# A change to a kernel

A Trainium2 kernel in raw Bass. Each change is traced through the code before it is run; then its result is given, and at the end why.

## The inputs

From the reference program:

~~~python
kernel_name = 'mk_prb_d1_jaxref_r4_e43d69'
_drawn_inputs = setup_inputs
def setup_inputs(seed: int=0):
    np.random.seed(seed)
    _w = jnp.asarray
    def _L0_attn_setup():
        import jax, jax.numpy as jnp
        import numpy as np
        import math
        D_MODEL = 256
        NUM_HEADS = 16
        D_HEAD = D_MODEL // NUM_HEADS
        N_FREQ = D_HEAD // 2 + 1
        COMPRESSION_RATIO = 0.5
        def _spectral_filter(t, mask):
            tf = jnp.fft.rfft(t, axis=-1)
            tf = tf * mask
            return jnp.fft.irfft(tf, n=t.shape[-1], axis=-1).astype(t.dtype)
        key = jax.random.key(seed)
        k_x, k_qkv, k_out, k_b, k_m = jax.random.split(key, 5)
        B, S = (2, 512)
        x = jax.random.normal(k_x, (B, S, D_MODEL), dtype=jnp.float32)
        w_qkv = jax.random.normal(k_qkv, (D_MODEL, 3 * D_MODEL), dtype=jnp.float32) / math.sqrt(D_MODEL)
        w_out = jax.random.normal(k_out, (D_MODEL, D_MODEL), dtype=jnp.float32) / math.sqrt(D_MODEL)
        b_out = jax.random.normal(k_b, (D_MODEL,), dtype=jnp.float32) * 0.01
        init_logit = math.log(COMPRESSION_RATIO / (1.0 - COMPRESSION_RATIO))
        mask_logits = init_logit + 0.1 * jax.random.normal(k_m, (N_FREQ,), dtype=jnp.float32)
        return {'x': x, 'w_qkv': w_qkv, 'w_out': w_out, 'b_out': b_out, 'mask_logits': mask_logits}
    _L0_attn_in = _L0_attn_setup()
    def _L0_ffn_setup():
        import jax, jax.numpy as jnp
        import numpy as np
        import math
        BETA = 0.9
        THRESHOLD = 1.0
        NUM_STEPS = 5
        ALPHA = 2.0
        @jax.custom_vjp
        def spike_fn(u):
            return (u > 0).astype(u.dtype)
        def _spike_fwd(u):
            return (spike_fn(u), u)
        def _spike_bwd(u, g):
            s = jnp.pi / 2.0 * ALPHA * u
            return (g * (ALPHA / 2.0) / (1.0 + s * s),)
        spike_fn.defvjp(_spike_fwd, _spike_bwd)
        key = jax.random.key(seed)
        k1, k2, k3 = jax.random.split(key, 3)
        n_embd = 256
        x = jax.random.normal(k1, (4, 512, n_embd), dtype=jnp.float32)
        W_fc = jax.random.normal(k2, (4 * n_embd, n_embd), dtype=jnp.float32) / math.sqrt(n_embd)
        W_proj = jax.random.normal(k3, (n_embd, 4 * n_embd), dtype=jnp.float32) / math.sqrt(4 * n_embd)
        return {'x': x, 'W_fc': W_fc, 'W_proj': W_proj}
    _L0_ffn_in = _L0_ffn_setup()
    _d = {'L0_attn_x': _L0_attn_in['x'], 'L0_attn_w_qkv': _L0_attn_in['w_qkv'], 'L0_attn_w_out': _L0_attn_in['w_out'], 'L0_attn_b_out': _L0_attn_in['b_out'], 'L0_attn_mask_logits': _L0_attn_in['mask_logits'], 'L0_ffn_W_fc': _L0_ffn_in['W_fc'], 'L0_ffn_W_proj': _L0_ffn_in['W_proj']}
    _x0 = _d['L0_attn_x']
    _d['L0_attn_x'] = jax.random.normal(jax.random.fold_in(jax.random.key(seed), 1), (2, 2048, 256), dtype=_x0.dtype)
    del _x0
    return _d
def setup_inputs(seed=0):
    import zlib
    import numpy as np
    out = dict(_drawn_inputs(seed))
    spreads = {}
    factors = {'L0_attn_b_out': 7.009, 'L0_attn_mask_logits': 35.705}
    for name, (base, spread) in spreads.items():
        noise = np.random.default_rng([zlib.crc32(name.encode()), seed]).standard_normal(out[name].shape)
        drawn = base * np.exp(spread * noise) if base else spread * noise
        out[name] = jnp.asarray(drawn.astype(out[name].dtype))
    for name, factor in factors.items():
        out[name] = (out[name] * factor).astype(out[name].dtype)
    return out
~~~

## The kernel

This version passes the check below. Parts that the changes do not touch are left out, as marked.

~~~python
from contextlib import ExitStack
import numpy as np
import concourse.bass as bass
from concourse import mybir
P = 128
B, S, D = 2, 2048, 256
H, DH = 16, 16
F = 4 * D
NF = DH // 2 + 1
TOK = B * S
KC = D // P
NT = TOK // P
TB = S // P
BLK = 512
NB = TOK // BLK
KT = BLK // P
QB = 2 * H * DH // P
FC = F // P
HALF = S // 2
ROWS = 4 * DH + 2
UNITS = 2 * TB
STEPS = 2 * TB
LEAD = 8
FIRST_MAX = 2 * (UNITS - LEAD)
LAG = 2
FIRST = 6
PS = 4
QK_BANKS = 2
AHEAD = [0, 4, 8, 8]
USES = 5
STACK = 6 * 16
SIDE = 4 * DH
SPIKES = 5
BETA = 0.9
EPS = 1e-5
SCALE = float(DH) ** -0.5
# ... lines 37 to 39 left out
ALU = mybir.AluOpType
ACT = mybir.ActivationFunctionType
AX = mybir.AxisListType.X
def build(nc, x, wqk, wv, wout, bout, logits, wfc, wproj, basis, eye, out):
    with ExitStack() as ctx:
        def sb(name, shape, dt=F32):
            return ctx.enter_context(nc.sbuf_tensor(name, shape, dt))
        def sem(name):
            return ctx.enter_context(nc.semaphore(name))
        qk_dram = nc.dram_tensor("qk_scratch", [2, H, 2, DH, TOK], F32, kind="Internal").ap()
        zero_dram = nc.dram_tensor("zero_scratch", [2, S], F32, kind="Internal").ap()
        xnT = sb("xnT", [P, KC, TOK])
        v_all = sb("v_all", [P, NT, D])
        attn = sb("attn", [P, NT, D])
        counts = sb("counts", [P, NT, D], BF16)
        qst = [sb(f"qst{i}", [ROWS, S], F32R) for i in range(2)]
        kst = [sb(f"kst{i}", [ROWS, S], F32R) for i in range(2)]
        qup = sb("qup", [P, S], F32R)
        kup = [sb(f"kup{i}", [P, HALF], F32R) for i in range(2)]
        probs = sb("probs", [P, PS, HALF])
# ... lines 60 to 62 left out
        wout_sb = sb("wout_sb", [P, KC, D])
        bout_sb = sb("bout_sb", [P, D])
        ident = sb("ident", [P, P])
        relu_sb = sb("relu_sb", [P, FC, P])
        hid_sb = sb("hid_sb", [P, FC, P])
        y_sb = sb("y_sb", [P, D])
        lif = sb("lif", [P, 7, D])
        o_sb = sb("o_sb", [P, 2, TB // 2, 32])
        pmax = sb("pmax", [P, TB, 4])
        nmax = sb("nmax", [P, 8])
        shift = sb("shift", [P, 16])
        shiftT = sb("shiftT", [16, P])
        rden = sb("rden", [P, TB // 2])
        stats = sb("stats", [P, KT, 6])
        meanvar = sb("meanvar", [P, KT, 2])
        rstd = sb("rstd", [P, 5, KT])
        carrier = sb("carrier", [P, 2])
        filt = sb("filt", [P, 3, NF])
        x_in = attn[:, 0:2 * KT, :].rearrange("p (b k) d -> p b k d", b=2)
        x_norm = attn[:, 2 * KT:4 * KT, :].rearrange("p (b k) d -> p b k d", b=2)
        xb = probs[:, 0:2, :].rearrange("p b (c t) -> p b c t", c=KC)
        hilo = [t.rearrange("p (c t) -> p c t", c=2) for t in
                (probs[:, 2, :], probs[:, 3, :], relu_sb[:, :, :].rearrange("p f t -> p (f t)"),
                 hid_sb[:, :, :].rearrange("p f t -> p (f t)"))]
        early = counts[:, :, :].bitcast(F32).rearrange("p a b -> p (a b)")
        basis_sb = early[:, 0:NF * P].rearrange("p (f e) -> p f e", f=NF)
# ... lines 89 to 92 left out
        at += KC * QB * P
        wv_sb = early[:, at:at + KC * D].rearrange("p (c e) -> p c e", c=KC)
        at += KC * D
        filter_sb = early[:, at:at + P]
        assert at + 2 * P <= NT * D // 2
        filter_acc = [filter_sb, early[:, at + P:at + 2 * P]]
        x_end = [t[:, :, :].rearrange("p f t -> p (f t)").rearrange("p (k d) -> p k d", k=KT)
                 for t in (relu_sb, hid_sb)]
        attn_end = v_all[:, 0:2 * KT, :].rearrange("p (b k) d -> p b k d", b=2)
        attnT_end = v_all[:, 2 * KT:4 * KT, :].rearrange("p (b k) d -> p b (k d)", b=2)
        out_end = v_all[:, 4 * KT:6 * KT, :].rearrange("p (b k) d -> p b k d", b=2)
        ring = ctx.enter_context(nc.psum_tensor("ring", [P, 3, HALF], F32))
        banks = ctx.enter_context(nc.psum_tensor("banks", [P, 2, BLK], F32))
        po, misc = banks[:, 0, :], banks[:, 1, :]
        even_slot, max_slot, odd_slot = (ring[:, k, :] for k in range(3))
        end_slot = [even_slot, odd_slot]
        def score_slot(g):
            return ring[:, (4 * (g // 2) + g % 2) % 3, :]
        def unit_slot(g):
            return ring[:, (4 * (g // 2) + 2 + g % 2) % 3, :]
        mx = max_slot.rearrange("p (c e) -> p c e", c=2)
        proj_end = [max_slot.rearrange("p (k d) -> p k d", k=KT),
                    banks[:, :, :].rearrange("p b (c d) -> p (b c) d", c=2)]
        ident_in = sem("ident_in")
        logits_in = sem("logits_in")
        const_in = sem("const_in")
        late_in = sem("late_in")
        preset = sem("preset")
        zero_out = sem("zero_out")
# ... lines 122 to 150 left out
        pv_done = sem("pv_done")
        vst_ready = sem("vst_ready")
        po_taken = sem("po_taken")
        misc_full = sem("misc_full")
        misc_taken = sem("misc_taken")
        den_ready = sem("den_ready")
        normalised = sem("normalised")
        squared = sem("squared")
        lif_step = sem("lif_step")
        lif_done = sem("lif_done")
        end_x = [sem(f"end_x{i}") for i in range(2)]
        end_staged = sem("end_staged")
        end_spikes = sem("end_spikes")
        end_tr = sem("end_tr")
        end_trT = sem("end_trT")
        end_proj = sem("end_proj")
        end_base = sem("end_base")
        end_sum = sem("end_sum")
        end_out = [sem(f"end_out{i}") for i in range(2)]
        x_blocks = x.rearrange("b (n k p) d -> (b n) p k d", k=KT, p=P)
        out_blocks = out.rearrange("b (n k p) d -> (b n) p k d", k=KT, p=P)
        def use(i, k):
            return USES * i + 3 + k
        SHIFT_1, DOWN, SHIFT_0, UP_A, UP_B = range(USES)
        shift_out = misc[0:16, 3 * P:4 * P]
        def qk_psum(w):
            return banks[:, w % QK_BANKS, :]
        block = ctx.enter_context(nc.Block())
        @block.sync
        def _(sp):
            def load_x(t, p):
                sp.dma_start(x_in[:, p], x_blocks[t]).then_inc(x_landed[p], 16)
            load_x(0, 0)
            sp.dma_start(filt[:, 0, :], logits.partition_broadcast(P)).then_inc(logits_in, 16)
            sp.dma_start(ident[:], eye).then_inc(ident_in, 16)
            sp.dma_start(basis_sb, basis).then_inc(const_in, 16)
            sp.dma_start(wqk_raw, wqk).then_inc(const_in, 16)
# ... lines 188 to 194 left out
            def store_block(t):
                for w in range(QB):
                    g = w % 2
                    sp.wait_ge(lo_done, QB * t + w + 1 + QK_BANKS)
                    for part in range(2):
                        dst = qk_dram[w // 2, g * 8:(g + 1) * 8, part, :, bass.ds(t * BLK, BLK)]
                        sp.dma_start(dst, hilo[w][:, part, :]).then_inc(stored[w], 16)
            def load_stack(h, b):
                tok = slice(b * S, (b + 1) * S)
                for part in range(2):
                    for dup in range(2):
                        r = (2 * part + dup) * DH
                        sp.dma_start(qst[b][r:r + DH, :].bitcast(F32), qk_dram[0, h, part, :, tok]).then_inc(stack_in[b], 16)
                for dup in range(2):
                    r = dup * 2 * DH
                    src = qk_dram[1, h, :, :, tok].rearrange("r d t -> (r d) t")
                    sp.dma_start(kst[b][r:r + 2 * DH, :].bitcast(F32), src).then_inc(stack_in[b], 16)
            def load_upper_keys(h, b):
                for dup in range(2):
                    r = SIDE + dup * 2 * DH
                    src = qk_dram[1, h, :, :, b * S:(b + 1) * S].rearrange("r d (u c e) -> (r d) u c e", u=2, c=2)
                    sp.dma_start(kup[b][r:r + 2 * DH, :].rearrange("p (u e) -> p u e", u=2).bitcast(F32),
                                 src[:, :, 1, :]).then_inc(kup_in[b], 16)
            def load_upper_queries(h, b, half):
                cols = slice(half * HALF, (half + 1) * HALF)
                for part in range(2):
                    for dup in range(2):
                        r = SIDE + (2 * part + dup) * DH
                        src = qk_dram[0, h, part, :, b * S + half * HALF:b * S + (half + 1) * HALF]
                        sp.dma_start(qup[r:r + DH, cols].bitcast(F32), src).then_inc(qup_in[half], 16)
            def store_shift(n, b, half):
                sp.wait_ge(misc_taken, n[1] + 1)
                for r in range(2):
                    dst = qst[b][4 * DH + r:4 * DH + r + 1, half * HALF:(half + 1) * HALF]
                    sp.dma_start(dst.bitcast(F32), shiftT[8 * r:8 * r + 8, :]).then_inc(shift_in, 16)
            def next_x(t, p):
                sp.wait_ge(ln_done, t + 1)
                load_x(t + 2, p)
            with sp.Fori(0, NB // 4) as n:
                for p in range(2):
                    next_x(2 * n + p, p)
                    store_block(2 * n + p)
            for t in range(NB // 2, NB):
# ... lines 238 to 248 left out
                if t == NB // 2:
                    sp.dma_start(wfc_sb[:], wfc.rearrange("(c p) e -> p c e", p=P)).then_inc(late_in, 16)
                if t == NB // 2 + 1:
                    sp.dma_start(wproj_sb[:], wproj.rearrange("(c p) e -> p c e", p=P)).then_inc(late_in, 16)
                if t == NB // 2 + 2:
                    sp.dma_start(wout_sb[:], wout.rearrange("(c p) e -> p c e", p=P)).then_inc(late_in, 16)
                    sp.dma_start(bout_sb[:], bout.partition_broadcast(P)).then_inc(late_in, 16)
            store_shift((0, 0), 0, 0)
            for w in range(QB):
                sp.wait_ge(stored[w], 32 * (NB + 1))
            def head(h, b, last=False):
                i = 2 * h + b
                if not last:
                    sp.wait_ge(exp_done, STEPS * i + 2)
                    load_stack(h + b, 1 - b)
                    load_upper_keys(h + b, 1 - b)
                    load_upper_queries(h + b, 1 - b, 0)
                store_shift((None, use(i, SHIFT_1)), b, 1)
                if not last:
                    sp.wait_ge(mx_ready, FIRST_MAX + STEPS * i + LEAD)
                    load_upper_queries(h + b, 1 - b, 1)
                    store_shift((None, use(i, SHIFT_0)), 1 - b, 0)
            for h in range(H - 1):
                for b in range(B):
                    head(h, b)
            head(H - 1, 0)
            head(H - 1, 1, last=True)
            def end_load(t, p):
                sp.dma_start(x_end[p], x_blocks[t]).then_inc(end_x[p], 16)
            sp.wait_ge(misc_full, use(NT - 1, DOWN) + 1)
            end_load(0, 0)
            end_load(1, 1)
            def end_store(t, p):
                sp.wait_ge(end_sum, t + 3)
                sp.dma_start(out_blocks[t], out_end[:, p]).then_inc(end_out[p], 16)
            with sp.Fori(0, NB // 2 - 1) as n:
                for p in range(2):
                    t = 2 * n + p
                    sp.wait_ge(end_spikes, t + 1)
                    end_load(t + 2, p)
                    end_store(t, p)
            for t in range(NB - 2, NB):
                end_store(t, t % 2)
            for p in range(2):
                sp.wait_ge(end_out[p], 16 * (NB // 2 + 1))
        @block.gpsimd
        def _(pool):
            pool.memset(probs[0:1, 3, :], 0.0).then_inc(preset, 1)
            pool.wait_ge(preset, 1)
            pool.memset(lif[:, 4, :], 0.0).then_inc(preset, 1)
            for i in range(2):
# ... lines 300 to 307 left out
            pool.sem_inc(lo_done, QK_BANKS)
            pool.sem_inc(mx_taken, 2)
            pool.sem_inc(exp_done, 2)
            pool.sem_inc(pv_done, PS)
            for w in range(QB):
                pool.sem_inc(stored[w], 32)
            for s in range(2):
                pool.sem_inc(end_out[s], 16)
            pool.sem_inc(squared, 2)
            for free in (v_taken, lif_done):
                pool.sem_inc(free, 1)
            for free in (end_tr, end_trT, end_proj, end_sum):
                pool.sem_inc(free, 2)
            with pool.Fori(0, NB // 2) as n:
                for p in range(2):
                    t = 2 * n + p
                    pool.wait_ge(xb_ready, t + 1)
                    pool.tensor_copy(xnT[:, :, bass.ds(t * BLK, BLK)], xb[:, p]).then_inc(xnt_copied, 1)
            def stage_v(h, b, after):
                pool.wait_ge(pv_done, after)
                pool.tensor_copy(vst[b][:, :, 0:DH],
                                 v_all[:, b * TB:(b + 1) * TB, bass.ds(h * DH, DH)]).then_inc(vst_ready, 1)
            pool.wait_ge(v_taken, NB + 1)
            stage_v(0, 0, PS)
            mem, decayed, upd, acc, zeros, *spks = (lif[:, k, :] for k in range(7))
            LIF_LINKS = 4 * (SPIKES - 1) + 2
            def square(tile, part, k):
                c = slice(part * FC // 2, (part + 1) * FC // 2)
                pool.wait_ge(misc_taken, use(tile - 1, k) + 1)
                pool.tensor_tensor(hid_sb[:, c], relu_sb[:, c], relu_sb[:, c], ALU.mult).then_inc(squared, 1)
            square(0, 0, UP_A)
            def head(h, b, last=False):
                i = 2 * h + b
                if not last:
                    stage_v(h + b, 1 - b, STEPS * i + PS)
                square(i, 1, UP_B)
                n = LIF_LINKS * i
                pool.wait_ge(misc_taken, use(i, DOWN) + 1)
                pool.tensor_tensor(acc, zeros, zeros, ALU.add)
                pool.tensor_scalar(spks[0], y_sb[:], 1.0, None, ALU.is_gt)
                pool.tensor_scalar(decayed, y_sb[:], BETA, None, ALU.mult).then_inc(lif_step, 1)
                for step in range(1, SPIKES):
                    pool.wait_ge(lif_step, n + 1)
                    pool.tensor_tensor(upd, decayed, y_sb[:], ALU.add).then_inc(lif_step, 1)
                    pool.wait_ge(lif_step, n + 2)
                    pool.tensor_tensor(mem, upd, spks[(step + 1) % 2], ALU.subtract).then_inc(lif_step, 1)
                    pool.wait_ge(lif_step, n + 3)
                    pool.tensor_tensor(acc, acc, spks[(step + 1) % 2], ALU.add).then_inc(lif_step, 1)
                    pool.tensor_scalar(spks[step % 2], mem, 1.0, None, ALU.is_gt)
                    pool.tensor_scalar(decayed, mem, BETA, None, ALU.mult).then_inc(lif_step, 1)
                    n += 4
                pool.wait_ge(lif_step, n + 1)
                pool.tensor_tensor(acc, acc, spks[(SPIKES - 1) % 2], ALU.add).then_inc(lif_step, 1)
                pool.wait_ge(lif_step, n + 2)
                pool.tensor_tensor(carrier[:, 1:2], zeros[:, 0:1], zeros[:, 0:1], ALU.add)
                pool.tensor_copy(counts[:, bass.ds(i, 1), :].rearrange("p a d -> p (a d)"), acc).then_inc(lif_done, 1)
                if not last:
                    square(i + 1, 0, UP_A)
# ... lines 366 to 371 left out
        def _(act):
            act.wait_ge(logits_in, 16)
            act.activation(filt[:, 1, :], filt[:, 0, :], ACT.Exp, scale=-1.0).then_inc(filt_act, 1)
            def deviation(t):
                act.wait_ge(var_ready, t + 1)
                act.activation(rstd[:, 1, :], rstd[:, 0, :], ACT.Sqrt).then_inc(std_ready, 1)
            def take_transposed(t, p):
                act.wait_ge(tr_done, t + 1 + 2)
                act.wait_ge(xnt_copied, t + 1)
                act.activation(xb[:, p], even_slot.rearrange("p (c e) -> p c e", c=KC),
                               ACT.Copy).then_inc(xb_ready, 1)
            def take_high(t):
                for w in range(QB):
                    act.wait_ge(qk_ready, QB * t + w + 1)
                    act.wait_ge(stored[w], 32 * (t + 1))
                    act.activation(hilo[w][:, 0, :].bitcast(F32R), qk_psum(w), ACT.Copy).then_inc(hi_ready, 1)
            def take_v(t):
                act.wait_ge(v_ready, t + 1)
                act.activation(v_all[:, bass.ds(t * KT, KT), :], odd_slot.rearrange("p (k d) -> p k d", k=KT),
                               ACT.Copy).then_inc(v_taken, 1)
            def take_shift(u, landed):
                act.wait_ge(misc_full, u + 1)
                act.wait_ge(shift_in, 32 * landed)
                act.activation(shiftT[:, :].bitcast(F32R), shift_out, ACT.Copy).then_inc(misc_taken, 1)
# ... lines 396 to 417 left out
            def exponentials(g, s):
                act.wait_ge(score_ready, g + 1)
                act.wait_ge(pv_done, g + 1)
                act.activation(probs[:, s % PS, :], score_slot(g), ACT.Exp, scale=SCALE).then_inc(exp_done, 1)
# ... lines 422 to 426 left out
            def head(h, b, last=False):
                i = 2 * h + b
                for s in range(FIRST, STEPS + FIRST):
                    if s == 10:
                        take_up(i, 1, UP_B)
                    if s == 12:
                        take_shift(use(i, SHIFT_1), 2 * i + 1)
                    if s == 26:
                        act.wait_ge(misc_full, use(i, DOWN) + 1)
                        act.wait_ge(lif_done, i + 1)
                        act.activation(y_sb[:], misc[:, 0:D], ACT.Copy).then_inc(misc_taken, 1)
                    if s == 28 and not last:
                        take_shift(use(i, SHIFT_0), 2 * i + 2)
                    if s == 34 and not last:
                        take_up(i + 1, 0, UP_A)
                    if s < STEPS or not last:
                        exponentials(STEPS * i + s, s)
# ... lines 444 to 449 left out
                exponentials(s, s)
            for h in range(H - 1):
                for b in range(B):
                    head(h, b)
            head(H - 1, 0)
            head(H - 1, 1, last=True)
            with act.Fori(0, NB // 2) as n:
                for p in range(2):
                    t = 2 * n + p
                    act.wait_ge(end_tr, t + 3)
                    act.wait_ge(end_proj, t + 1)
                    act.activation(attnT_end[:, p], end_slot[p], ACT.Copy).then_inc(end_trT, 1)
        @block.tensor
        def _(pe):
            def transpose_block(t, p):
                pe.wait_ge(ln_done, t + 1)
                for c in range(KC):
                    for k in range(KT):
                        mm = pe.transpose(even_slot[:, c * BLK + k * P:c * BLK + (k + 1) * P],
                                          x_norm[:, p, k, c * P:(c + 1) * P], ident[:])
                mm.then_inc(tr_done, 1)
            def fold_filter():
                pe.wait_ge(const_in, 48)
                pe.wait_ge(filt_dve, NF + 2)
                for w in range(QB):
                    for c in range(KC):
                        mm = pe.matmul(odd_slot[:, c * BLK + w * P:c * BLK + (w + 1) * P],
                                       wqk_raw[:, w, c * P:(c + 1) * P], filter_acc[(NF - 1) % 2],
                                       start=True, stop=True)
                mm.then_inc(fold_done, 1)
            def first_max(n):
                tile, chunk, c = n // 4, n % 4, n % 2
# ... lines 482 to 507 left out
            def next_transpose(t, p):
                pe.wait_ge(xb_ready, t)
                transpose_block(t, p)
# ... lines 511 to 520 left out
            def first_shift():
                pe.wait_ge(shift_split, 1)
                pe.wait_ge(lo_done, QB * NB + QK_BANKS)
                pe.matmul(shift_out, shift[:], ident[:], start=True, stop=True).then_inc(misc_full, 1)
# ... lines 525 to 537 left out
            def transpose_shift(n, u):
                pe.wait_ge(shift_split, n + 1)
                pe.wait_ge(misc_taken, u)
                pe.matmul(shift_out, shift[:], ident[:], start=True, stop=True)
# ... lines 542 to 563 left out
            def taken(g):
                return FIRST_MAX + 2 + g + 1
# ... lines 566 to 615 left out
            def down(f):
                return pe.matmul(misc[:, 0:D], hid_sb[:, f, :], wproj_sb[:, f, :],
                                 start=(f == 0), stop=(f == FC - 1))
            def head(h, b, last=False):
                i = 2 * h + b
                def beside(s):
                    if s == 6:
                        up(i, 6)
                    if s == 8:
                        up(i, 7).then_inc(misc_full, 1)
                    if s == 10:
                        transpose_shift(2 * i + 1, use(i, SHIFT_1))
                        pe.wait_ge(squared, 2 * i + 3)
                        down(0).then_inc(misc_full, 1)
                    if s == 12:
                        pe.wait_ge(misc_taken, use(i, DOWN))
                        down(1)
                    if s in (14, 16):
                        down((s - 10) // 2)
                    if s == 18:
                        pe.wait_ge(squared, 2 * i + 4)
                        down(4)
                    if s in (20, 22):
                        down((s - 10) // 2)
                    if s == 24:
                        down(7).then_inc(misc_full, 1)
                    if last:
                        return
                    if s == 26:
                        transpose_shift(2 * i + 2, use(i, SHIFT_0))
                        up(i + 1, 0).then_inc(misc_full, 1)
                    if s == 28:
                        pe.wait_ge(misc_taken, use(i, UP_A))
                        up(i + 1, 1)
                    if s == 30:
                        up(i + 1, 2)
                    if s == 32:
                        up(i + 1, 3).then_inc(misc_full, 1)
                    if s == 34:
                        pe.wait_ge(misc_taken, use(i, UP_B))
                        up(i + 1, 4)
                    if s == 36:
                        up(i + 1, 5)
                for s in range(FIRST, STEPS + FIRST, 2):
                    pair(h, b, s, last, lambda: beside(s))
            for n in range(chunk, 2 * (UNITS - LEAD)):
                first_max(n)
            pe.wait_ge(v_taken, NB + 1)
            pe.wait_ge(late_in, 64)
            pe.wait_ge(xnt_copied, NB + 2)
            def first_up(s):
                if s == 0:
                    pe.wait_ge(misc_taken, use(-1, UP_A))
                    up(0, 0)
                    up(0, 1)
                if s == 2:
                    up(0, 2)
                    up(0, 3).then_inc(misc_full, 1)
                if s == 4:
                    pe.wait_ge(misc_taken, use(-1, UP_B))
                    up(0, 4)
                    up(0, 5)
            for s in range(0, FIRST, 2):
                pair(0, 0, s, beside=lambda: first_up(s))
            for h in range(H - 1):
                for b in range(B):
                    head(h, b)
            head(H - 1, 0)
            head(H - 1, 1, last=True)
            def end_transpose(t, p):
                pe.wait_ge(end_staged, t + 1)
                pe.wait_ge(end_trT, t + 1)
                for c in range(KC):
                    for k in range(KT):
                        mm = pe.transpose(end_slot[p][:, c * BLK + k * P:c * BLK + (k + 1) * P],
                                          attn_end[:, p, k, c * P:(c + 1) * P], ident[:])
                mm.then_inc(end_tr, 1)
            def end_project(t, p):
                pe.wait_ge(end_trT, t + 3)
                pe.wait_ge(end_sum, t + 1)
                for k in range(KT):
                    for c in range(KC):
                        mm = pe.matmul(proj_end[p][:, k, :],
                                       attnT_end[:, p, c * BLK + k * P:c * BLK + (k + 1) * P], wout_sb[:, c, :],
                                       start=(c == 0), stop=(c == KC - 1))
                mm.then_inc(end_proj, 1)
            end_transpose(0, 0)
            with pe.Fori(0, NB // 2 - 1) as n:
                for p in range(2):
                    t = 2 * n + p
                    end_transpose(t + 1, 1 - p)
                    end_project(t, p)
            end_transpose(NB - 1, 1)
            end_project(NB - 2, 0)
            end_project(NB - 1, 1)
        @block.vector
        def _(dve):
            LN_LINKS = 7
            def normalise(t, n, p):
                base = LN_LINKS * t
                dve.wait_ge(x_landed[p], 16 * (n + 1))
                for k in range(KT):
                    last = dve.bn_stats(stats[:, k, :], x_in[:, p, k, :])
                last.then_inc(ln_step, 1)
                dve.wait_ge(ln_step, base + 1)
                dve.memset(carrier[:, 0:1], 0.0)
                for k in range(KT):
                    last = dve.bn_aggr(meanvar[:, k, :], stats[:, k, :])
                last.then_inc(ln_step, 1)
                dve.wait_ge(ln_step, base + 2)
                dve.tensor_scalar(rstd[:, 0, :], meanvar[:, :, 1], EPS, None, ALU.add).then_inc(var_ready, 1)
                dve.wait_ge(std_ready, t + 1)
                dve.reciprocal(rstd[:, 2, :], rstd[:, 1, :]).then_inc(ln_step, 1)
                dve.wait_ge(ln_step, base + 3)
                dve.tensor_tensor(rstd[:, 3, :], rstd[:, 2, :], rstd[:, 2, :], ALU.mult).then_inc(ln_step, 1)
                dve.wait_ge(ln_step, base + 4)
                dve.tensor_tensor(rstd[:, 4, :], rstd[:, 3, :], rstd[:, 0, :], ALU.mult).then_inc(ln_step, 1)
                dve.wait_ge(ln_step, base + 5)
                dve.tensor_scalar(rstd[:, 3, :], rstd[:, 4, :], -0.5, 1.5, ALU.mult, ALU.add).then_inc(ln_step, 1)
                dve.wait_ge(ln_step, base + 6)
                dve.tensor_tensor(rstd[:, 4, :], rstd[:, 3, :], rstd[:, 2, :], ALU.mult).then_inc(ln_step, 1)
                dve.wait_ge(ln_step, base + 7)
                dve.wait_ge(tr_done, t + 1)
                for k in range(KT):
                    last = dve.tensor_scalar(x_norm[:, p, k, :], x_in[:, p, k, :], meanvar[:, k, 0:1],
                                             rstd[:, 4, k:k + 1], ALU.subtract, ALU.mult)
                last.then_inc(ln_done, 1)
            def build_filter():
                dve.wait_ge(filt_act, 1)
                dve.tensor_scalar(filt[:, 2, :], filt[:, 1, :], 1.0, None, ALU.add).then_inc(filt_dve, 1)
                dve.wait_ge(filt_dve, 1)
                dve.reciprocal(filt[:, 0, :], filt[:, 2, :]).then_inc(filt_dve, 1)
                dve.wait_ge(filt_dve, 2)
                dve.wait_ge(const_in, 48)
                for f in range(NF):
                    to, gate = filter_acc[f % 2], filt[:, 0, f:f + 1]
                    if f == 0:
                        dve.tensor_scalar(to, basis_sb[:, f, :], gate, None, ALU.mult).then_inc(filt_dve, 1)
                    else:
                        dve.wait_ge(filt_dve, f + 2)
                        dve.scalar_tensor_tensor(out=to, in0=basis_sb[:, f, :], scalar=gate, in1=filter_acc[1 - f % 2],
                                                 op0=ALU.mult, op1=ALU.add).then_inc(filt_dve, 1)
            def first_max(n):
                tile, chunk = n // 4, n % 4
                dve.wait_ge(mx_ready, n + 1)
                dve.tensor_reduce(pmax[:, tile, chunk:chunk + 1], mx[:, n % 2, :], AX, ALU.max).then_inc(mx_taken, 1)
            def unit_max(g, s):
                unit = (s - LEAD) % UNITS
                tile, first = unit // 2, 2 * (unit % 2)
                dve.wait_ge(mx_ready, FIRST_MAX + g + 1)
                dve.tensor_reduce(pmax[:, tile, first:first + 2],
                                  unit_slot(g).rearrange("p (c e) -> p c e", c=2), AX, ALU.max).then_inc(mx_taken, 1)
            def low_parts(t, n=None):
                for w in range(QB):
# ... lines 770 to 773 left out
                    dve.tensor_tensor(hilo[w][:, 1, :].bitcast(F32R), qk_psum(w), hilo[w][:, 0, :],
                                      ALU.subtract).then_inc(lo_done, 1)
            def split_shift(link, n, half, chunks=None):
                if link == 0:
                    dve.wait_ge(mx_taken, chunks + 2)
# ... lines 779 to 781 left out
                    dve.wait_ge(max_step, 2 * n + 1)
                    dve.tensor_copy(shift[:, 0:8].bitcast(F32R), nmax[:]).then_inc(max_step, 1)
                if link == 2:
                    dve.wait_ge(max_step, 2 * n + 2)
                    dve.tensor_tensor(shift[:, 8:16].bitcast(F32R), nmax[:], shift[:, 0:8],
                                      ALU.subtract).then_inc(shift_split, 1)
            normalise(0, 0, 0)
            build_filter()
            normalise(1, 0, 1)
            with dve.Fori(0, NB // 4) as n:
                for p in range(2):
                    t = 2 * n + p
                    low_parts(t)
# ... lines 795 to 808 left out
            for n in range(chunk, 2 * (UNITS - LEAD)):
                first_max(n)
            def take_output(h, b, half):
                n = 2 * (2 * h + b) + half
                dve.wait_ge(pv_done, (n + 1) * TB + PS)
                dve.transpose(o_sb[:, half, :, :].rearrange("p t e -> p (t e)"),
                              po[:, half * D:(half + 1) * D]).then_inc(po_taken, 1)
            def normalise_output(h, b, half):
                n = 2 * (2 * h + b) + half
                dve.wait_ge(po_taken, n + 1)
                dve.reciprocal(rden[:], o_sb[:, half, :, DH]).then_inc(den_ready, 1)
                dve.wait_ge(den_ready, n + 1)
                first = b * TB + half * (TB // 2)
                dve.tensor_tensor(attn[:, first:first + TB // 2, bass.ds(h * DH, DH)], o_sb[:, half, :, 0:DH],
                                  rden[:, :].rearrange("p (t a) -> p t a", a=1).broadcast_to([P, TB // 2, DH]),
                                  ALU.mult).then_inc(normalised, 1)
            for s in range(FIRST):
                unit_max(s, s)
            def head(h, b, last=False):
                i = 2 * h + b
                for s in range(FIRST, STEPS + FIRST):
                    g = STEPS * i + s
                    if s == TB + LAG:
                        take_output(h, b, 0)
                    if s == STEPS + LAG:
                        take_output(h, b, 1)
                    for half, start in ((1, LEAD), (0, LEAD + TB)):
                        if s == start and (half or not last):
                            for link in range(3):
                                split_shift(link, 2 * i + 2 - half, half, FIRST_MAX + g)
                    if s < LEAD or not last:
                        unit_max(g, s)
                    if s == TB + LAG:
                        normalise_output(h, b, 0)
                    if s == STEPS + LAG:
                        normalise_output(h, b, 1)
            for h in range(H - 1):
                for b in range(B):
                    head(h, b)
            head(H - 1, 0)
            head(H - 1, 1, last=True)
            def end_stage(t, p):
                dve.wait_ge(end_tr, t + 1)
                dve.tensor_copy(attn_end[:, p], attn[:, bass.ds(t * KT, KT), :]).then_inc(end_staged, 1)
            def end_base_of(t, n, p):
                dve.wait_ge(end_x[p], 16 * (n + 1))
                dve.wait_ge(end_out[p], 16 * n + 16)
                dve.scalar_tensor_tensor(out=out_end[:, p], in0=counts[:, bass.ds(t * KT, KT), :],
                                         scalar=1.0 / SPIKES, in1=x_end[p],
                                         op0=ALU.mult, op1=ALU.add).then_inc(end_spikes, 1)
                dve.wait_ge(end_spikes, t + 1)
                dve.tensor_tensor(out_end[:, p], out_end[:, p],
                                  bout_sb[:, :].rearrange("p (k d) -> p k d", k=1).broadcast_to([P, KT, D]),
                                  ALU.add).then_inc(end_base, 1)
            def end_add(t, p):
                dve.wait_ge(end_base, t + 1)
                dve.wait_ge(end_proj, t + 3)
                dve.tensor_tensor(out_end[:, p], proj_end[p], out_end[:, p], ALU.add).then_inc(end_sum, 1)
            dve.wait_ge(normalised, 2 * NT)
            dve.wait_ge(pv_done, STEPS * NT + PS)
            end_stage(0, 0)
            end_stage(1, 1)
            dve.wait_ge(late_in, 64)
            dve.wait_ge(lif_done, NT)
            with dve.Fori(0, NB // 2 - 1) as n:
                for p in range(2):
                    t = 2 * n + p
                    end_base_of(t, n, p)
                    end_stage(t + 2, p)
                    end_add(t, p)
            end_base_of(NB - 2, NB // 2 - 1, 0)
            end_add(NB - 2, 0)
            dve.wait_ge(lif_done, NT + 1)
            end_base_of(NB - 1, NB // 2 - 1, 1)
            end_add(NB - 1, 1)
def filter_basis():
    e = np.arange(DH)
    one = np.zeros((NF, DH, DH))
    for f in range(NF):
        weight = 1.0 if f in (0, DH // 2) else 2.0
        one[f] = weight / DH * np.cos(2 * np.pi * f * (e[:, None] - e[None, :]) / DH)
    full = np.zeros((P, NF, P), np.float32)
    for g in range(P // DH):
        full[g * DH:(g + 1) * DH, :, g * DH:(g + 1) * DH] = one.transpose(1, 0, 2)
    return full
def kernel(L0_attn_x, L0_attn_w_qkv, L0_attn_w_out, L0_attn_b_out, L0_attn_mask_logits, L0_ffn_W_fc, L0_ffn_W_proj):
# ... lines 895 to 912 left out
    args = {
        name: nc.dram_tensor(name, a.shape, mybir.dt.from_np(a.dtype), kind="ExternalInput").ap()
        for name, a in arrays.items()
    }
    out = nc.dram_tensor("out", (B, S, D), F32, kind="ExternalOutput").ap()
# ... lines 918 to 921 left out
~~~

## The check

Each version is built for the chip and then run in the instruction-level simulator with its race detector on. The run must end, and the outputs must be finite and agree with the reference within bounds. A version can fail by a data race, a semaphore race, a deadlock, NaN or inf, wrong values, a read of memory that it has not written, or a refusal by the build. The simulator fills memory that was never written with NaN and refuses most reads of bytes that still belong to an earlier tile.

## Change 1, to the kernel above

~~~diff
--- before.py
+++ after.py
@@ -50,7 +50,7 @@
         zero_dram = nc.dram_tensor("zero_scratch", [2, S], F32, kind="Internal").ap()
         xnT = sb("xnT", [P, KC, TOK])
         v_all = sb("v_all", [P, NT, D])
-        attn = sb("attn", [P, NT, D])
+        attnT = sb("attnT", [P, KC, TOK])
         counts = sb("counts", [P, NT, D], BF16)
         qst = [sb(f"qst{i}", [ROWS, S], F32R) for i in range(2)]
         kst = [sb(f"kst{i}", [ROWS, S], F32R) for i in range(2)]
@@ -68,6 +68,8 @@
         y_sb = sb("y_sb", [P, D])
         lif = sb("lif", [P, 7, D])
         o_sb = sb("o_sb", [P, 2, TB // 2, 32])
+        o_scaled = sb("o_scaled", [P, TB // 2, 32])
+        o_turned = [sb(f"o_turned{i}", [P, D]) for i in range(2)]
         pmax = sb("pmax", [P, TB, 4])
         nmax = sb("nmax", [P, 8])
         shift = sb("shift", [P, 16])
@@ -78,8 +80,8 @@
         rstd = sb("rstd", [P, 5, KT])
         carrier = sb("carrier", [P, 2])
         filt = sb("filt", [P, 3, NF])
-        x_in = attn[:, 0:2 * KT, :].rearrange("p (b k) d -> p b k d", b=2)
-        x_norm = attn[:, 2 * KT:4 * KT, :].rearrange("p (b k) d -> p b k d", b=2)
+        x_in = attnT[:, 0, 0:2 * KT * D].rearrange("p (b k d) -> p b k d", b=2, k=KT)
+        x_norm = attnT[:, 0, 2 * KT * D:4 * KT * D].rearrange("p (b k d) -> p b k d", b=2, k=KT)
         xb = probs[:, 0:2, :].rearrange("p b (c t) -> p b c t", c=KC)
         hilo = [t.rearrange("p (c t) -> p c t", c=2) for t in
                 (probs[:, 2, :], probs[:, 3, :], relu_sb[:, :, :].rearrange("p f t -> p (f t)"),
@@ -96,23 +98,17 @@
         filter_sb = early[:, at:at + P]
         assert at + 2 * P <= NT * D // 2
         filter_acc = [filter_sb, early[:, at + P:at + 2 * P]]
-        x_end = [t[:, :, :].rearrange("p f t -> p (f t)").rearrange("p (k d) -> p k d", k=KT)
-                 for t in (relu_sb, hid_sb)]
-        attn_end = v_all[:, 0:2 * KT, :].rearrange("p (b k) d -> p b k d", b=2)
-        attnT_end = v_all[:, 2 * KT:4 * KT, :].rearrange("p (b k) d -> p b (k d)", b=2)
-        out_end = v_all[:, 4 * KT:6 * KT, :].rearrange("p (b k) d -> p b k d", b=2)
+        ends = [xnT[:, t // 4, (t % 4) * KT * D:(t % 4 + 1) * KT * D].rearrange("p (k d) -> p k d", k=KT) for t in range(NB)]
         ring = ctx.enter_context(nc.psum_tensor("ring", [P, 3, HALF], F32))
         banks = ctx.enter_context(nc.psum_tensor("banks", [P, 2, BLK], F32))
         po, misc = banks[:, 0, :], banks[:, 1, :]
         even_slot, max_slot, odd_slot = (ring[:, k, :] for k in range(3))
-        end_slot = [even_slot, odd_slot]
         def score_slot(g):
             return ring[:, (4 * (g // 2) + g % 2) % 3, :]
         def unit_slot(g):
             return ring[:, (4 * (g // 2) + 2 + g % 2) % 3, :]
         mx = max_slot.rearrange("p (c e) -> p c e", c=2)
-        proj_end = [max_slot.rearrange("p (k d) -> p k d", k=KT),
-                    banks[:, :, :].rearrange("p b (c d) -> p (b c) d", c=2)]
+        proj_end = [ring[:, k, :].rearrange("p (k d) -> p k d", k=KT) for k in range(3)]
         ident_in = sem("ident_in")
         logits_in = sem("logits_in")
         const_in = sem("const_in")
@@ -158,15 +154,15 @@
         squared = sem("squared")
         lif_step = sem("lif_step")
         lif_done = sem("lif_done")
-        end_x = [sem(f"end_x{i}") for i in range(2)]
-        end_staged = sem("end_staged")
-        end_spikes = sem("end_spikes")
-        end_tr = sem("end_tr")
-        end_trT = sem("end_trT")
+        o_blank = sem("o_blank")
+        out_turned = sem("out_turned")
+        out_moved = [[sem(f"out_moved{b}_{half}") for half in range(2)] for b in range(B)]
+        end_x = [sem(f"end_x{i}") for i in range(NB)]
+        end_bias = sem("end_bias")
         end_proj = sem("end_proj")
         end_base = sem("end_base")
         end_sum = sem("end_sum")
-        end_out = [sem(f"end_out{i}") for i in range(2)]
+        end_out = sem("end_out")
         x_blocks = x.rearrange("b (n k p) d -> (b n) p k d", k=KT, p=P)
         out_blocks = out.rearrange("b (n k p) d -> (b n) p k d", k=KT, p=P)
         def use(i, k):
@@ -227,6 +223,14 @@
                 for r in range(2):
                     dst = qst[b][4 * DH + r:4 * DH + r + 1, half * HALF:(half + 1) * HALF]
                     sp.dma_start(dst.bitcast(F32), shiftT[8 * r:8 * r + 8, :]).then_inc(shift_in, 16)
+            def move_output(i, half):
+                n, h, b = 2 * i + half, i // 2, i % 2
+                sp.wait_ge(out_turned, n + 1)
+                row, col = h * DH % P, b * S + half * HALF
+                dst = attnT[row:row + DH, h * DH // P, col:col + HALF].rearrange("e (t j q) -> e t j q", j=4, q=32)
+                for j in range(4):
+                    src = o_turned[half][32 * j:32 * j + DH, :].rearrange("e (t q) -> e t q", q=32)
+                    sp.dma_start(dst[:, :, j, :], src).then_inc(out_moved[b][half], 16)
             def next_x(t, p):
                 sp.wait_ge(ln_done, t + 1)
                 load_x(t + 2, p)
@@ -263,34 +267,29 @@
                     load_stack(h + b, 1 - b)
                     load_upper_keys(h + b, 1 - b)
                     load_upper_queries(h + b, 1 - b, 0)
+                if i:
+                    move_output(i - 1, 1)
                 store_shift((None, use(i, SHIFT_1)), b, 1)
                 if not last:
                     sp.wait_ge(mx_ready, FIRST_MAX + STEPS * i + LEAD)
                     load_upper_queries(h + b, 1 - b, 1)
+                else:
+                    sp.wait_ge(misc_full, use(i - 1, UP_B) + 1)
+                    for t in range(NB):
+                        sp.dma_start(ends[t], x_blocks[t]).then_inc(end_x[t], 16)
+                move_output(i, 0)
+                if not last:
                     store_shift((None, use(i, SHIFT_0)), 1 - b, 0)
             for h in range(H - 1):
                 for b in range(B):
                     head(h, b)
             head(H - 1, 0)
             head(H - 1, 1, last=True)
-            def end_load(t, p):
-                sp.dma_start(x_end[p], x_blocks[t]).then_inc(end_x[p], 16)
-            sp.wait_ge(misc_full, use(NT - 1, DOWN) + 1)
-            end_load(0, 0)
-            end_load(1, 1)
-            def end_store(t, p):
-                sp.wait_ge(end_sum, t + 3)
-                sp.dma_start(out_blocks[t], out_end[:, p]).then_inc(end_out[p], 16)
-            with sp.Fori(0, NB // 2 - 1) as n:
-                for p in range(2):
-                    t = 2 * n + p
-                    sp.wait_ge(end_spikes, t + 1)
-                    end_load(t + 2, p)
-                    end_store(t, p)
-            for t in range(NB - 2, NB):
-                end_store(t, t % 2)
-            for p in range(2):
-                sp.wait_ge(end_out[p], 16 * (NB // 2 + 1))
+            move_output(B * H - 1, 1)
+            for t in range(NB):
+                sp.wait_ge(end_sum, t + 1)
+                sp.dma_start(out_blocks[t], ends[t]).then_inc(end_out, 16)
+            sp.wait_ge(end_out, 16 * NB)
         @block.gpsimd
         def _(pool):
             pool.memset(probs[0:1, 3, :], 0.0).then_inc(preset, 1)
@@ -311,13 +310,9 @@
             pool.sem_inc(pv_done, PS)
             for w in range(QB):
                 pool.sem_inc(stored[w], 32)
-            for s in range(2):
-                pool.sem_inc(end_out[s], 16)
             pool.sem_inc(squared, 2)
             for free in (v_taken, lif_done):
                 pool.sem_inc(free, 1)
-            for free in (end_tr, end_trT, end_proj, end_sum):
-                pool.sem_inc(free, 2)
             with pool.Fori(0, NB // 2) as n:
                 for p in range(2):
                     t = 2 * n + p
@@ -341,6 +336,13 @@
                 if not last:
                     stage_v(h + b, 1 - b, STEPS * i + PS)
                 square(i, 1, UP_B)
+                if last:
+                    pool.wait_ge(late_in, 64)
+                    for t in range(NB):
+                        pool.wait_ge(end_x[t], 16)
+                        pool.tensor_tensor(ends[t], ends[t],
+                                           bout_sb[:, :].rearrange("p (k d) -> p k d", k=1).broadcast_to([P, KT, D]),
+                                           ALU.add).then_inc(end_bias, 1)
                 n = LIF_LINKS * i
                 pool.wait_ge(misc_taken, use(i, DOWN) + 1)
                 pool.tensor_tensor(acc, zeros, zeros, ALU.add)
@@ -453,12 +455,6 @@
                     head(h, b)
             head(H - 1, 0)
             head(H - 1, 1, last=True)
-            with act.Fori(0, NB // 2) as n:
-                for p in range(2):
-                    t = 2 * n + p
-                    act.wait_ge(end_tr, t + 3)
-                    act.wait_ge(end_proj, t + 1)
-                    act.activation(attnT_end[:, p], end_slot[p], ACT.Copy).then_inc(end_trT, 1)
         @block.tensor
         def _(pe):
             def transpose_block(t, p):
@@ -682,32 +678,16 @@
                     head(h, b)
             head(H - 1, 0)
             head(H - 1, 1, last=True)
-            def end_transpose(t, p):
-                pe.wait_ge(end_staged, t + 1)
-                pe.wait_ge(end_trT, t + 1)
-                for c in range(KC):
-                    for k in range(KT):
-                        mm = pe.transpose(end_slot[p][:, c * BLK + k * P:c * BLK + (k + 1) * P],
-                                          attn_end[:, p, k, c * P:(c + 1) * P], ident[:])
-                mm.then_inc(end_tr, 1)
-            def end_project(t, p):
-                pe.wait_ge(end_trT, t + 3)
-                pe.wait_ge(end_sum, t + 1)
+            for t in range(NB):
+                pe.wait_ge(out_moved[t * BLK // S][t * BLK % S // HALF], 64 * H)
+                if t >= 3:
+                    pe.wait_ge(end_sum, t - 2)
                 for k in range(KT):
+                    tok = t * BLK + k * P
                     for c in range(KC):
-                        mm = pe.matmul(proj_end[p][:, k, :],
-                                       attnT_end[:, p, c * BLK + k * P:c * BLK + (k + 1) * P], wout_sb[:, c, :],
+                        mm = pe.matmul(proj_end[t % 3][:, k, :], attnT[:, c, tok:tok + P], wout_sb[:, c, :],
                                        start=(c == 0), stop=(c == KC - 1))
                 mm.then_inc(end_proj, 1)
-            end_transpose(0, 0)
-            with pe.Fori(0, NB // 2 - 1) as n:
-                for p in range(2):
-                    t = 2 * n + p
-                    end_transpose(t + 1, 1 - p)
-                    end_project(t, p)
-            end_transpose(NB - 1, 1)
-            end_project(NB - 2, 0)
-            end_project(NB - 1, 1)
         @block.vector
         def _(dve):
             LN_LINKS = 7
@@ -785,6 +765,7 @@
                     dve.wait_ge(max_step, 2 * n + 2)
                     dve.tensor_tensor(shift[:, 8:16].bitcast(F32R), nmax[:], shift[:, 0:8],
                                       ALU.subtract).then_inc(shift_split, 1)
+            dve.memset(o_scaled[:, :, DH:32], 0.0).then_inc(o_blank, 1)
             normalise(0, 0, 0)
             build_filter()
             normalise(1, 0, 1)
@@ -818,10 +799,21 @@
                 dve.wait_ge(po_taken, n + 1)
                 dve.reciprocal(rden[:], o_sb[:, half, :, DH]).then_inc(den_ready, 1)
                 dve.wait_ge(den_ready, n + 1)
-                first = b * TB + half * (TB // 2)
-                dve.tensor_tensor(attn[:, first:first + TB // 2, bass.ds(h * DH, DH)], o_sb[:, half, :, 0:DH],
+                dve.tensor_tensor(o_scaled[:, :, 0:DH], o_sb[:, half, :, 0:DH],
                                   rden[:, :].rearrange("p (t a) -> p t a", a=1).broadcast_to([P, TB // 2, DH]),
                                   ALU.mult).then_inc(normalised, 1)
+                dve.wait_ge(normalised, n + 1)
+                if n >= 2:
+                    past = n // 2 - 1
+                    dve.wait_ge(out_moved[past % 2][half], 64 * (past // 2 + 1))
+                else:
+                    dve.wait_ge(o_blank, 1)
+                dve.transpose(o_turned[half][:], o_scaled[:, :, :].rearrange("p t e -> p (t e)")).then_inc(out_turned, 1)
+            def end_base_of(t):
+                dve.wait_ge(end_bias, t + 1)
+                dve.wait_ge(lif_done, min(4 * t + 5, NT + 1))
+                dve.scalar_tensor_tensor(out=ends[t], in0=counts[:, t * KT:(t + 1) * KT, :], scalar=1.0 / SPIKES,
+                                         in1=ends[t], op0=ALU.mult, op1=ALU.add).then_inc(end_base, 1)
             for s in range(FIRST):
                 unit_max(s, s)
             def head(h, b, last=False):
@@ -840,6 +832,9 @@
                         unit_max(g, s)
                     if s == TB + LAG:
                         normalise_output(h, b, 0)
+                    if last and s == TB + LAG + 1:
+                        for t in range(NB - 1):
+                            end_base_of(t)
                     if s == STEPS + LAG:
                         normalise_output(h, b, 1)
             for h in range(H - 1):
@@ -847,40 +842,11 @@
                     head(h, b)
             head(H - 1, 0)
             head(H - 1, 1, last=True)
-            def end_stage(t, p):
-                dve.wait_ge(end_tr, t + 1)
-                dve.tensor_copy(attn_end[:, p], attn[:, bass.ds(t * KT, KT), :]).then_inc(end_staged, 1)
-            def end_base_of(t, n, p):
-                dve.wait_ge(end_x[p], 16 * (n + 1))
-                dve.wait_ge(end_out[p], 16 * n + 16)
-                dve.scalar_tensor_tensor(out=out_end[:, p], in0=counts[:, bass.ds(t * KT, KT), :],
-                                         scalar=1.0 / SPIKES, in1=x_end[p],
-                                         op0=ALU.mult, op1=ALU.add).then_inc(end_spikes, 1)
-                dve.wait_ge(end_spikes, t + 1)
-                dve.tensor_tensor(out_end[:, p], out_end[:, p],
-                                  bout_sb[:, :].rearrange("p (k d) -> p k d", k=1).broadcast_to([P, KT, D]),
-                                  ALU.add).then_inc(end_base, 1)
-            def end_add(t, p):
+            end_base_of(NB - 1)
+            for t in range(NB):
                 dve.wait_ge(end_base, t + 1)
-                dve.wait_ge(end_proj, t + 3)
-                dve.tensor_tensor(out_end[:, p], proj_end[p], out_end[:, p], ALU.add).then_inc(end_sum, 1)
-            dve.wait_ge(normalised, 2 * NT)
-            dve.wait_ge(pv_done, STEPS * NT + PS)
-            end_stage(0, 0)
-            end_stage(1, 1)
-            dve.wait_ge(late_in, 64)
-            dve.wait_ge(lif_done, NT)
-            with dve.Fori(0, NB // 2 - 1) as n:
-                for p in range(2):
-                    t = 2 * n + p
-                    end_base_of(t, n, p)
-                    end_stage(t + 2, p)
-                    end_add(t, p)
-            end_base_of(NB - 2, NB // 2 - 1, 0)
-            end_add(NB - 2, 0)
-            dve.wait_ge(lif_done, NT + 1)
-            end_base_of(NB - 1, NB // 2 - 1, 1)
-            end_add(NB - 1, 1)
+                dve.wait_ge(end_proj, t + 1)
+                dve.tensor_tensor(ends[t], proj_end[t % 3], ends[t], ALU.add).then_inc(end_sum, 1)
 def filter_basis():
     e = np.arange(DH)
     one = np.zeros((NF, DH, DH))
~~~

### Trace

1. The hunks, in order.
   - `attn` becomes `attnT` [128,2,4096] F32. `o_scaled` (1 KiB per partition) and two `o_turned` (1 KiB each) are new.
   - `x_in` and `x_norm` move onto `attnT[:,0,:]`.
   - The end buffers become `ends[t]` over `xnT`; `proj_end` becomes the three ring slots.
   - Semaphores: `end_staged`, `end_spikes`, `end_tr` and `end_trT` go; `o_blank`, `out_turned`, `out_moved[b][half]`, eight `end_x`, `end_bias` and a single `end_out` come.
   - SP gains `move_output` and early x loads, and loses the end loop.
   - Pool loses presets and gains bias adds in the last head.
   - ACT loses the end copies; PE loses end transposes and projects from `attnT`.
   - DVE gains a memset, a second transpose and an earlier `end_base_of`, and loses staging.

2. Space, in bytes per partition. xnT, v_all and attnT give 98304; counts 16384; qst and kst 32768; qup and kup 16384; probs 16384, reaching 180224. wout, bout, ident, relu, hid, y, lif and o_sb add 22016. Small tensors add about 1220. The new ones add 3072. The declarations of vst, wfc_sb and wproj_sb are left out; with f32 weights of 8192 each and a vst pair near 4096, the total is about 227012. The active partition is 229376. That is close, and three declarations are unseen. The printed growth is 3072 bytes; nothing printed shows an overflow, so some doubt stays.

3. Do views fit? `x_norm` ends at 4·4·256 = 4096 = TOK. `ends[7]` is chunk 1, columns 3072 to 4096. Both stay in bounds.

4. Is the layout right? The first transpose gives `o_sb[32j+q,t,e]`, with token t·128+32j+q in the half. The second, in 32×32 blocks, gives `o_turned[32j+e,32t+q]`. `move_output` takes rows 32j to 32j+15 and writes `dst[:,:,j,:]` under `"e (t j q)"` with j=4, q=32, so t=8. Row is h·16%128 and chunk h·16//128: h=0 gives row 0 chunk 0; h=9 row 16 chunk 1; h=15 row 112 chunk 1. This is the channel order that `wout_sb[:, c, :]` expects.

5. Does the second transpose read unwritten bytes? Columns DH:32 come from `dve.memset(o_scaled[:, :, DH:32], 0.0)`, waited on through `o_blank` for n=0 and 1. Columns 0:DH come from the multiply, with `dve.wait_ge(normalised, n + 1)` between. The Trainium skill's VectorE page warns that program order does not secure a same-engine read-after-write; this wait does. `normalised` has no preset and rises once per call, so n+1 is exact.

6. Could the next multiply overwrite `o_scaled` while the last transpose reads it? Both are on VectorE, whose queue is strict FIFO, and the later call comes sixteen steps on, with `take_output` between, whose `po_taken` increment that call waits for before its multiply. That increment comes from a transpose issued after the earlier read, so the later write follows the earlier read.

7. `o_turned[half]` reuse: at n=2, past=0, wait `out_moved[0][0]` ≥ 64; at n=33, past=15, `out_moved[1][1]` ≥ 64·8; at n=63, past=30, `out_moved[0][1]` ≥ 1024. `move_output` adds 4·16 per (b,half,h), so those are exact totals. Can a later group of the same semaphore fill the count early? Group i+2 needs `out_turned` of i+2, issued by DVE only after it waited for groups i and i+1. One group is in flight per semaphore.

8. Does SP block in a cycle? In head i it waits `out_turned` ≥ 2i for `move_output(i-1,1)` before storing SHIFT_1. DVE produces that at s=34 of head i-1, after `pv_done` ≥ 32i+4, the end of head i-1. The half-1 shift of head i is split by DVE only later (s=8) and transposed by PE at s=10. Earlier steps use the half-0 shift, stored already. The exact lag inside `pair` and `times_v` is left out, but PS=4 probability slots keep PV within four steps of the exponentials. Next, `move_output(i,0)` waits for DVE s=18, while SHIFT_0 behind it is split at s=24. No cycle appears.

9. First writes to `attnT` chunk 0 overlay `x_in` and `x_norm`. The DMA waits `out_turned`, hence DVE, hence `pv_done` from PE, whose queue had completed all x transposes; DVE's own x reads also precede. Ordered.

10. Loads into `xnT`: `sp.wait_ge(misc_full, use(i - 1, UP_B) + 1)` at i=31 is use(30,4)+1 = 150+3+4+1 = 158. The use numbering starts at use(-1,SHIFT_0)=0, the first shift. At s=8 `up(31,7)` raises the count to 158, the last `up`. MATMULs complete in program order, so all earlier `xnT` readers on PE are finished.

11. Pool then waits `late_in` 64 (four loads) and `end_x[t]` 16. Are the additions legal? All operands are SBUF f32; no PSUM. Pool reaches this after `square(31,1)`, so down's `squared` 66 is met beforehand. The loads sit after SHIFT_1, which ACT handles at s=12. Pool's stall delays LIF 31 and the `end_bias` that DVE waits for; ACT's `lif_done` ≥ 32 at s=26 is met by LIF 30 with the preset 1.

12. DVE at s=19 of the last head runs `end_base_of` 0 to 6. `lif_done` thresholds: t=0: 5, t=3: 17, t=6: 29, which is preset 1 plus 4t+4; t=7: 33. `end_bias` needs SP loads already issued before `move_output(31,0)`. Does PE need DVE meanwhile? `unit_max` stops at s=7 and no half-0 split follows in the last head. The PE waits inside `pair` are partly unseen. No cycle shows.

13. Projection into the ring: who still reads those banks? ACT's last exponentials read slots 1 and 2 (g=1022: 2044%3=1). PE's last PV consumes their output, so it must follow them; that wait is in `times_v`, left out. DVE's last `unit_max`, g=999, precedes the s=8 split whose `shift_split` 64 PE awaited at s=10. Closed.

14. PE waits `out_moved[b][half]` ≥ 1024: t=0 uses [0][0], t=3 [0][1], t=7 [1][1], each all sixteen heads. Slot reuse: t=3 waits `end_sum` 1, t=7 waits 5, matching slot t-3. Presets on `end_sum` and `end_proj` are gone along with the +2 and +3 thresholds. Each group finishes before the next `start` in its bank, so clearing bits harms nothing.

15. Tail: DVE waits `end_base` t+1 and `end_proj` t+1, with one PSUM input. SP issues `move_output(31,1)` before waiting on `end_sum`, so t=6 gets its rows. Stores follow `end_sum` t+1; the final 128 is eight DMAs.

16. No certain fault was met. The riskiest access is the x load over `xnT`, closed by the `misc_full` 158 wait; next is `o_turned` reuse, closed by `out_moved`. Residual doubt lies in SBUF space and unseen lines. The forecast is a pass.

Verdict before the run: it passes the check (chance of passing: 80 in 100).

### Result

The version passed the check.

## Why change 1 passed

A near version failed with a semaphore race:

~~~text
SemaphoreRace: DVE (I-23091) waits for semaphore $154 out_moved0 >= 1984, which can be met by SP (I-1322) (incremented it to 1936), SP (I-1323) (incremented it to 1952), SP (I-1324) (incremented it to 1968), SP (I-1325) (incremented it to 1984) and also by SP (I-1330) (incremented it to 2000), SP (I-1331) (incremented it to 2016), SP (I-1332) (incremented it to 2032), SP (I-1333) (incremented it to 2048): on hardware the wait may pass after either.
~~~

From that version to this one:

~~~diff
--- before.py
+++ after.py
@@ -157,5 +157,5 @@
         o_blank = sem("o_blank")
         out_turned = sem("out_turned")
-        out_moved = [sem(f"out_moved{i}") for i in range(B)]
+        out_moved = [[sem(f"out_moved{b}_{half}") for half in range(2)] for b in range(B)]
         end_x = [sem(f"end_x{i}") for i in range(NB)]
         end_bias = sem("end_bias")
@@ -231,5 +231,5 @@
                 for j in range(4):
                     src = o_turned[half][32 * j:32 * j + DH, :].rearrange("e (t q) -> e t q", q=32)
-                    sp.dma_start(dst[:, :, j, :], src).then_inc(out_moved[b], 16)
+                    sp.dma_start(dst[:, :, j, :], src).then_inc(out_moved[b][half], 16)
             def next_x(t, p):
                 sp.wait_ge(ln_done, t + 1)
@@ -680,5 +680,5 @@
             head(H - 1, 1, last=True)
             for t in range(NB):
-                pe.wait_ge(out_moved[t * BLK // S], 16 * 4 * 2 * H)
+                pe.wait_ge(out_moved[t * BLK // S][t * BLK % S // HALF], 64 * H)
                 if t >= 3:
                     pe.wait_ge(end_sum, t - 2)
@@ -806,5 +806,5 @@
                 if n >= 2:
                     past = n // 2 - 1
-                    dve.wait_ge(out_moved[past % 2], 64 * (2 * (past // 2) + half + 1))
+                    dve.wait_ge(out_moved[past % 2][half], 64 * (past // 2 + 1))
                 else:
                     dve.wait_ge(o_blank, 1)
~~~

The riskiest place is reuse of `o_turned[half]`: its second transpose may overwrite the buffer only after the four DMAs of the earlier `move_output` have read it. The line that keeps this right is `dve.wait_ge(out_moved[past % 2][half], 64 * (past // 2 + 1))`.

In the near version both halves of a batch raised one semaphore. The failing wait is for 1984 = 64·31, which fits only past//2 = 15 with half 0: past = 30, n = 62. The message's increments 1936 to 1984 are likely `move_output(30, 0)`, and 2000 to 2048 `move_output(30, 1)`. SP may issue the second once `out_turned` reaches 62, which DVE does at n = 61, before it waits at n = 62. Both groups can then be in flight, and increments of the second can fill the count for the first. The Trainium skill's DMA page states the rule: two DMAs in flight that share a semaphore can let a wait pass before the earlier one has landed.

With one semaphore per batch and half, the next group on it is that of i+2. It needs `out_turned` from a transpose that DVE issues after passing the waits for i and i+1. So only one group is in flight per semaphore, and 1024 at n = 62 can be met only by all sixteen groups.

The trace in hindsight. The forecast was right. Step 7 decided it: it asked whether a later group could fill the count early, and closed that with DVE's waits for groups i and i+1. The near version had these waits too, but there the other half's group came next on the same semaphore without a wait between. Step 14's "+2" is only the old preset, since the old waits on `end_sum` and `end_proj` stood at t + 1 and t + 3. Recounted: n = 33 gives 64·8 = 512, n = 63 gives 1024, and step 10's 150+3+4+1 is 158.

Step 2's total rests on left-out declarations and guessed sizes, and sets aside the SBUF page's 16 KiB reserve; the pass settles that the build found room. Steps 8, 12 and 13 lean on lines left out of `pair` and `times_v`; the run found no deadlock and no race there. Step 6 rests on the `po_taken` wait together with the FIFO order of VectorE; the run reported nothing there, which by itself is no proof for the chip.

To carry over. When DMA groups signal the release of two alternating buffers, check for each intermediate wait whether the other buffer's group can be in flight on the same semaphore. A semaphore per buffer holds if each further group on it is issued only after the wait for the previous one.
